# A change to a kernel

A Trainium2 kernel in raw Bass. Each change is traced through the code before it is run; then its result is given, and at the end why.

## The inputs

From the reference program:

~~~python
kernel_name = 'mk_gnn_preln_d2_gnn_r8_1e4cef'
~~~

The reference program's inputs, by name, type and shape:

~~~text
x: float32 [12500, 256]
src: int32 [212500]
dst: int32 [212500]
edge_type_16: int32 [212500]
edge_weight1: float32 [212500, 1]
L0_gnn_Wq: float32 [256, 256]
L0_gnn_bq: float32 [256]
L0_gnn_Wk: float32 [256, 256]
L0_gnn_bk: float32 [256]
L0_gnn_Wv: float32 [256, 256]
L0_gnn_bv: float32 [256]
L0_gnn_Wo: float32 [256, 256]
L0_gnn_bo: float32 [256]
L1_gnn_weight: float32 [16, 256, 256]
L1_gnn_gate_weight: float32 [16, 256, 1]
~~~

## The kernel

This version passes the check below. Parts that the changes do not touch are left out, as marked.

~~~python
import concourse.bass as bass
from concourse import mybir
from contextlib import ExitStack
F32 = mybir.dt.float32
F32R = mybir.dt.float32r
BF16 = mybir.dt.bfloat16
I32 = mybir.dt.int32
ALU = mybir.AluOpType
ACT = mybir.ActivationFunctionType
AX = mybir.AxisListType
P = 128
D = 256
C = D // P
H = 8
HD = D // H
R = 16
N = 12500
# ... lines 18 to 24 stand in the diff
LAST = BLOCKS - 1
LAST_B = -(-TAIL // P)
LAST_P = TAIL // LAST_B
# ... lines 28 to 31 left out
ROW = 2 * D + H
AGG = D + H
EPS = 1e-5
NEG = -3e38
TINY = 1e-30
QG = [4, 4, 4, 2]
T2 = -(-E // P)
TRIPLES = -(-T2 // 3)
GT = 12
GROUPS = -(-T2 // GT)
ROW_TILES = 2 * GT
LIST_ROWS = -(-T2 // ROW_TILES)
OFFSETS = ((0, 13), (4, 21), (11, 30))
HX = D + R
# ... lines 46 to 56 left out
def cleared_sems(nc, ctx):
    held = []
    def clear():
        nc.clear_and_free_semaphores(held)
        nc.all_engine_barrier()
    def sem(name):
        held.append(nc.alloc_semaphore(name))
        return held[-1]
    ctx.callback(clear)
    return sem
# ... lines 67 to 72 left out
def wait(eng, sem, value):
    if not isinstance(value, int) or value > 0:
        eng.wait_ge(sem, value)
# ... lines 76 to 80 left out
def groups_of(i):
    return [4, 4, 1] if i == LAST else QG
# ... lines 83 to 87 left out
def build(nc, x, src, dst, etype, eweight, wq, bq, wk, bk, wv, bv, wo, bo, wrel, wgate, out):
# ... lines 89 to 94 left out
    agg_rows = dram("agg_rows", [N + P, AGG], F32)
    x1_rows = dram("x1_rows", [N, D], F32)
    h_rows = dram("h_rows", [N, HX], F32)
    base_rows = dram("base_rows", [4, 2 * LIST_ROWS], F32)
    run_flags = dram("run_flags", [BLOCKS, 2 * P], F32)
    end_rows = dram("end_rows", [2, BLOCKS], I32)
    fault_rows = dram("fault_rows", [BLOCKS, 3], F32)
    max_rows = dram("max_rows", [N + P, H], F32)
    acc_rows = dram("acc_rows", [N + P, D], F32)
    with ExitStack() as whole:
        def keep(name, shape, dt=F32):
            return whole.enter_context(nc.sbuf_tensor(name, shape, dt))
# ... lines 107 to 114 stand in the diff
        uneven = keep("uneven", [P, 1], I32)
        with ExitStack() as first:
            def early(name, shape, dt=F32):
                return first.enter_context(nc.sbuf_tensor(name, shape, dt))
            src_idx = early("src_idx", [P, BLOCKS, B], I32)
            local = early("local", [P, BLOCKS, B])
            new_run = early("new_run", [P, BLOCKS, B])
            not_first = early("not_first", [P, BLOCKS, B])
            not_last = early("not_last", [P, BLOCKS, B])
            base = early("base", [P, BLOCKS], I32)
            is_last = early("is_last", [P, BLOCKS])
# ... lines 126 to 139 stand in the diff
        key_list = keep("key_list", [P, LIST_ROWS, ROW_TILES])
        weight_list = keep("weight_list", [P, LIST_ROWS, ROW_TILES])
        type_list = keep("type_list", [P, LIST_ROWS, ROW_TILES], BF16)
# ... lines 143 to 149 stand in the diff
                low_base, out)
# ... lines 151 to 159 stand in the diff
        def ps(name, shape, dt=F32):
            return ctx.enter_context(nc.psum_tensor(name, shape, dt))
        sem = cleared_sems(nc, ctx)
# ... lines 163 to 178 left out
        kv = [sb(f"kv_two{u}", [P, 2, 2 * D]) for u in range(2)]
# ... lines 180 to 244 left out
        def _(sp):
# ... lines 246 to 253 left out
            def store_kv(j):
# ... lines 255 to 257 left out
                if j < TWOS - 1:
                    sp.dma_start(two(kv_rows, j), kv[u][:, :, :]).then_inc(kv_out[u], 16)
                else:
                    sp.dma_start(kv_rows[row0(2 * j):row0(2 * j) + P, :], kv[u][:, 0, :]).then_inc(kv_out[u], 16)
                    sp.dma_start(kv_rows[N - P + OVER:N, :], kv[u][OVER:P, 1, :]).then_inc(kv_out[u], 16)
# ... lines 263 to 289 left out
            for u in range(2):
                stores = len(range(u, TWOS, 2)) + (1 if (TWOS - 1) % 2 == u else 0)
                sp.wait_ge(kv_out[u], 16 * stores)
# ... lines 293 to 299 stand in the diff
            def load_rows(tile, flat, landed):
                pool.dma_start(tile[0:FULL, :], flat[0:FULL * P * B].rearrange("(s e) -> s e", e=P * B)
                               ).then_inc(landed, 16)
                pool.dma_start(tile[FULL:BLOCKS, :].rearrange("s (p t) -> s p t", t=B)[:, 0:LAST_P, 0:LAST_B],
                               flat[FULL * P * B:E].rearrange("(s p t) -> s p t", s=1, t=LAST_B)).then_inc(landed, 16)
            pool.wait_ge(rows_set, 1)
            load_rows(dst_rows, dst, rows_in)
            last_of = dst[FULL * P * B:E].rearrange("(s p t) -> s p t", s=1, t=LAST_B)[:, :, LAST_B - 1:LAST_B]
# ... lines 308 to 311 left out
            load_rows(src_rows, src, src_in)
# ... lines 313 to 326 left out
            pool.dma_start(fault_rows[:, :], fault[:, :]).then_inc(scratch_out, 16)
            pool.wait_ge(scratch_out, 48)
            pool.dma_start(fault_row[0:1, :], fault_rows.rearrange("p j -> (p j)").unsqueeze(0)).then_inc(scratch_in, 16)
            pool.wait_ge(list_stores, 48)
        @block.scalar
        def _(act):
# ... lines 333 to 398 left out
        def _(pe):
# ... lines 400 to 414 left out
            def list_turned(r):
                rows, steps_of, _, out = turned_list(r)
# ... lines 417 to 440 left out
        def _(dve):
# ... lines 442 to 484 left out
            done = [0]
# ... lines 486 to 490 left out
            def runs(blocks):
# ... lines 492 to 511 left out
            def lists(n):
# ... lines 513 to 552 left out
                elif n == 10:
                    laid_all()
                    nc.vector.tensor_scalar(flags[:, :, :], flags[:, :, :], NEG, None, ALU.mult).then_inc(flags_got, 1)
# ... lines 556 to 586 left out
                elif n == 27:
                    dve.wait_ge(scratch_in, 48)
                    nc.vector.tensor_reduce(fault_max[:, :], fault_row[:, :], AX.X, ALU.max).then_inc(fault_got, 1)
# ... lines 590 to 595 left out
            for c in range(C):
                dve.wait_ge(w_hi_got, 2 * c + 2)
                nc.vector.tensor_tensor(heads_apart(w_lo[:, c, 0:D]), heads_inside(w_all[:, c, 0:D]),
                                        heads_apart(w_hi[:, c, 0:D].bitcast(F32)), ALU.subtract).then_inc(w_lo_got, 1)
                nc.vector.tensor_tensor(w_lo[:, c, D:2 * D], w_all[:, c, D:2 * D],
                                        w_hi[:, c, D:2 * D].bitcast(F32), ALU.subtract).then_inc(w_lo_got, 1)
# ... lines 602 to 623 left out
def attend(nc, hT_rows, kv_rows, run_flags, local_rows, agg_rows, ident, iota_row, iota_col, src_idx, local, new_run,
           not_first, not_last, base, is_last, carry_row, w_q, b_q, ones_row):
    with ExitStack() as ctx:
        def sb(name, shape, dt=F32):
# ... lines 628 to 636 stand in the diff
        local_wide = [sb(f"local_wide{u}", [P, P * B], BF16) for u in range(2)]
# ... lines 638 to 655 stand in the diff
        faded = sb("faded", [P, AGG])
        carry_hot = sb("carry_hot", [P, P])
# ... lines 658 to 660 left out
        q_ps = ps("q_ps", [P, D])
        list_ps = small_ps[0:H, 0:2 * P]
# ... lines 663 to 669 stand in the diff
        wide_in = [sem(f"wide_in{u}") for u in range(2)]
        agg_out = [sem(f"agg_out{u}") for u in range(RING)]
        tables_set = sem("tables_set")
        wide_got, oT_got, qe_put, prod_got = sem("wide_got"), sem("oT_got"), sem("qe_put"), sem("prod_got")
        dist_got, hot_got, starts_got = sem("dist_got"), sem("hot_got"), sem("starts_got")
# ... lines 675 to 686 stand in the diff
            def store(i):
                u = i % RING
                sp.wait_ge(sums_got, i + 1)
                if i > 0:
                    sp.wait_ge(agg_out[(i - 1) % RING], 16 * ((i - 1) // RING + 1))
                sp.nop(nofuse=True)
                sp.dma_start(agg_rows[bass.ds(firsts.pop(i), P), :], sums[u][:, :]).then_inc(agg_out[u], 16)
            def loads(i):
# ... lines 695 to 697 left out
                sp.dma_start(local_wide[v][:, :], local_rows[i:i + 1, :].broadcast_to([P, P * B])
                             ).then_inc(wide_in[v], 16)
                wait(sp, q_put, i - 1)
# ... lines 701 to 706 stand in the diff
                             run_flags[i:i + 1, :].broadcast_to([H, 2 * P])).then_inc(flags_in[v], 16)
# ... lines 708 to 715 stand in the diff
                sp.wait_ge(agg_out[u], 16 * len(range(u, BLOCKS, RING)))
# ... lines 717 to 724 stand in the diff
                        out=kv[u][:, t, 0:2 * D], out_offset=None, in_=kv_rows,
                        in_offset=bass.IndirectOffsetOnAxis(ap=src_idx[:, i, t:t + 1],
                                                            axis=0)).then_inc(kv_in[u][t // QG[0]], 16)
        @block.vector
        def _(dve):
            nc.vector.memset(one[:, :], 1.0).then_inc(tables_set, 1)
            for v in range(2):
                nc.vector.memset(starts[v][:, :], NEG).then_inc(tables_set, 1)
                nc.vector.memset(list_flags[v][:, :], NEG).then_inc(tables_set, 1)
            nc.vector.memset(list_fwd[:, :, :], 0.0).then_inc(tables_set, 1)
# ... lines 735 to 742 stand in the diff
                nc.vector.tensor_tensor(k, k, qe_ps[g % 2][:, 0:groups[g], :], ALU.mult).then_inc(prod_got, 1)
            def query_low(i):
                v = i % 2
                dve.wait_ge(q_hi_got, i + 1)
# ... lines 747 to 766 stand in the diff
                dve.wait_ge(flags_in[v], 16 * (i // 2 + 1))
                dve.wait_ge(list_put, i + 1)
                nc.vector.tensor_tensor_scan(list_fwd[:, v, :], list_flags[v][:, 0:2 * P], list_ps,
                                             list_fwd[:, 1 - v, 2 * P - 1:2 * P], ALU.add, ALU.max).then_inc(lfwd_got, 1)
                lmax = list_max[:, :, :].rearrange("h p j -> h (p j)")
                dve.wait_ge(lfwd_got, i + 1)
                nc.vector.tensor_tensor_scan(lmax[:, ::-1], list_flags[v][:, 1:2 * P + 1][:, ::-1],
                                             list_fwd[:, v, ::-1], 0.0, ALU.add, ALU.max).then_inc(lmax_got, 1)
                dve.wait_ge(lmax_got, i + 1)
                nc.vector.tensor_scalar(drop[:, :], list_fwd[:, 1 - v, 2 * P - 1:2 * P],
                                        list_max[:, 0, 0:1], 0.0, ALU.subtract, ALU.min).then_inc(drop_got, 1)
            def exponents(i):
                wide = [P, H, B]
                dve.wait_ge(back_put, i + 1)
                nc.vector.tensor_tensor(seg_first[:, :, :], back_ps[:, 0, :].unsqueeze(2).broadcast_to(wide),
# ... lines 782 to 798 stand in the diff
                    v = kv[u][:, rows, D:2 * D].rearrange("p t (d h) -> p t d h", h=H)
                    e = e_ps[:, :, rows].rearrange("p h t -> p t h").unsqueeze(2).broadcast_to([P, len(part), HD, H])
                    nc.vector.tensor_tensor(v, v, e, ALU.mult).then_inc(ev_got, 1)
            def carry(i):
                nc.vector.tensor_scalar(carry_hot[:, :], iota_row[:, :], carry_row[:, i:i + 1], is_last[:, i - 1:i],
                                        ALU.is_equal, ALU.mult)
                dve.wait_ge(fade_got, i + 1)
                dve.wait_ge(sums_got, i)
                nc.vector.tensor_tensor(
                    faded[:, :].rearrange("p (d h) -> p d h", h=H),
# ... lines 809 to 832 stand in the diff
        def _(act):
            def turned(i):
# ... lines 835 to 839 left out
                wait(act, qe_put, len(QG) * (i - 1))
                nc.scalar.activation(onehotT[v][:, :, :], local_wide[v][:, :].rearrange("n (t p) -> n t p", t=B), ACT.Relu,
                                     bias=one[:, 0:1], scale=-1.0).then_inc(oT_got, 1)
            def query_high(i):
                act.wait_ge(q_put, i + 1)
# ... lines 845 to 855 stand in the diff
                    last = nc.scalar.activation(onehot[v][:, t, :], iota_row[:, :], ACT.Abs,
                                                bias=local[:, i, t:t + 1], scale=-1.0)
                last.then_inc(dist_got, 1)
                act.wait_ge(dist_got, i + 1)
                n = columns_of(i)
# ... lines 861 to 866 stand in the diff
                u = i % RING
                act.wait_ge(agg_done, i + 1)
                wait(act, agg_out[u], 16 * (i // RING))
                nc.scalar.copy(sums[u][:, :], sum_ps[:, :]).then_inc(sums_got, 1)
            act.wait_ge(tables_set, TABLES)
# ... lines 872 to 889 stand in the diff
                v = i % 2
# ... lines 891 to 905 stand in the diff
                for t in halves_of(i)[half]:
                    last = nc.tensor.matmul(sum_ps[:, :], onehot[i % 2][:, t, :], kv[u][:, t, D:ROW], start=t == 0,
                                            stop=t == B - 1 and i == 0)
                if half == 0:
                    return
                if i > 0:
                    pe.wait_ge(carried_got, i)
                    last = nc.tensor.matmul(sum_ps[:, :], carry_hot[:, :], faded[:, :], start=False, stop=True)
# ... lines 914 to 920 stand in the diff
                pe.wait_ge(drop_got, i + 1)
                pe.nop(nofuse=True)
                nc.tensor.matmul(drop_ps, drop[:, 0:1].broadcast_to([H, P]), ident[0:H, 0:H], start=True, stop=True)
                nc.tensor.transpose(back_ps[:, 0, :], list_max[:, :, 0], ident[0:H, 0:H])
                nc.tensor.transpose(back_ps[:, 1, :], list_max[:, :, 1], ident[0:H, 0:H]).then_inc(back_put, 1)
            def queries(i):
                v = i % 2
                pe.wait_ge(hT_in[v], 16 * (i // 2 + 1))
# ... lines 929 to 961 stand in the diff
            return ctx.enter_context(nc.sbuf_tensor(name, shape, dt))
        def ps(name, shape, dt=F32):
            return ctx.enter_context(nc.psum_tensor(name, shape, dt))
        def sem(name):
            return ctx.enter_context(nc.semaphore(name))
# ... lines 967 to 969 left out
        part_rels = [slice(part * R // PARTS, (part + 1) * R // PARTS) for part in range(PARTS)]
        w_o = sb("w_o", [P, C, D])
        b_o = sb("b_o", [P, D])
        gate_w = sb("gate_w", [P, C, R])
        staged = [sb(f"w_staged{u}", [P, C, R // PARTS, D]) for u in range(2)]
# ... lines 975 to 1047 left out
        def _(sp):
            def load(k):
# ... lines 1050 to 1053 left out
                sp.dma_start(agg[u][:, :], agg_rows[row0(k):row0(k) + P, :]).then_inc(agg_in[u], 16)
# ... lines 1055 to 1058 left out
            def store_x1(k):
# ... lines 1060 to 1062 left out
                sp.dma_start(x1_rows[rows, :], tile).then_inc(tile_out[k % TURN], 16)
            def store_h(k):
# ... lines 1065 to 1068 left out
                sp.dma_start(h_rows[rows, :], tile).then_inc(tile_out[k % TURN], 16)
# ... lines 1070 to 1076 left out
            for k in range(3):
                load(k)
                if k == 0:
                    sp.dma_start(w_o[:, :, :], wo.rearrange("(c p) d -> p c d", p=P)).then_inc(consts_in, 16)
                    sp.dma_start(b_o[:, :], bo.partition_broadcast(P)).then_inc(consts_in, 16)
                    sp.dma_start(gate_w[:, :, :], wgate.rearrange("(c p) r -> p c r", p=P)).then_inc(consts_in, 16)
            for k in range(TILES + LAST_STEP):
# ... lines 1084 to 1093 left out
                if k == 14:
                    sp.wait_ge(ends_got, 1)
                    sp.nop(nofuse=True)
                    sp.dma_start(base_rows.rearrange("w (s b) -> s b w", b=2),
                                 firsts[:, :].rearrange("s (b w) -> s b w", w=4), allow_slow_non_contiguous=True
                                 ).then_inc(base_out, 16)
                if k == 20:
                    sp.wait_ge(base_out, 16)
                    for w in range(4):
                        sp.dma_start(first_of[32 * w:32 * w + 32, :], base_rows[w, :].partition_broadcast(32)
                                     ).then_inc(base_in, 16)
                    sp.dma_start(group_first[:, :], base_rows[0, :].partition_broadcast(P)).then_inc(base_in, 16)
            for u in range(TURN):
# ... lines 1107 to 1112 stand in the diff
                               flat[0:FULL_ROWS * ROW_TILES * P].rearrange("(s e) -> s e", e=ROW_TILES * P)
                               ).then_inc(lists_in, 16)
                pool.dma_start(tile[FULL_ROWS:LIST_ROWS, 0:REST],
                               flat[FULL_ROWS * ROW_TILES * P:E].rearrange("(s e) -> s e", s=1)).then_inc(lists_in, 16)
            pool.wait_ge(consts_in, 48)
            for k in range(TILES):
# ... lines 1119 to 1121 left out
                nc.gpsimd.tensor_tensor(xb[k % 4][:, :], xt[k % 3][:, :], b_o[:, :], ALU.add).then_inc(xb_got, 1)
        @block.vector
        def _(dve):
# ... lines 1125 to 1128 left out
            done = [0]
            def then(ins):
                done[0] += 1
                ins.then_inc(laid, 1)
            def laid_all():
                dve.wait_ge(laid, done[0])
            def attention(k):
# ... lines 1136 to 1142 left out
                nc.vector.tensor_tensor(
                    att[v][:, :].rearrange("p (d h) -> p d h", h=H),
                    agg[k % 3][:, 0:D].rearrange("p (d h) -> p d h", h=H),
                    inv[v][:, :].unsqueeze(1).broadcast_to([P, HD, H]), ALU.mult).then_inc(att_got, 1)
            def residual(k):
# ... lines 1148 to 1152 left out
                nc.vector.tensor_tensor(x1[k % TURN][:, :], o_ps[v][:, :], xb[k % 4][:, :], ALU.add).then_inc(x1_got, 1)
# ... lines 1154 to 1167 left out
            def weights_low(part):
                rels = part_rels[part]
                dve.wait_ge(w_hi_got, part + 1)
                nc.vector.tensor_tensor(w_lo[:, :, rels, :], staged[part % 2][:, :, :, :],
                                        w_hi[:, :, rels, :].bitcast(F32), ALU.subtract).then_inc(w_lo_got, 1)
# ... lines 1173 to 1269 left out
        def _(act):
# ... lines 1271 to 1319 left out
        def _(pe):
# ... lines 1321 to 1378 left out
def collect(nc, h_rows, x1_rows, iota_wide, w_hi, w_lo, src_list, key_list, weight_list, type_list, place, low_shift,
            low_base, out):
    with ExitStack() as ctx:
        def sb(name, shape, dt=F32):
            return ctx.enter_context(nc.sbuf_tensor(name, shape, dt))
        def ps(name, shape, dt=F32):
            return ctx.enter_context(nc.psum_tensor(name, shape, dt))
        def sem(name):
            return ctx.enter_context(nc.semaphore(name))
        iota_row = iota_wide[:, 0:P]
        widths = [R * (high - low) for low, high in OFFSETS]
        whole = R * OFFSETS[-1][1]
# ... lines 1391 to 1393 left out
        h_lo = [sb(f"hc_lo{u}", [P, 3, D], F32R) for u in range(2)]
        hot = [sb(f"hot{u}", [P, hot_at[2] + widths[2]], F32R) for u in range(2)]
# ... lines 1396 to 1402 stand in the diff
        product = sb("product", [P, D])
        put_at = sb("put_at", [P, P])
# ... lines 1405 to 1414 left out
        chosen_got, logit_got, gate_got, scale_got = sem("chosen_got"), sem("logit_got"), sem("gate_got"), sem("scale_got")
# ... lines 1416 to 1419 left out
        block = ctx.enter_context(nc.Block())
        SPAN = OFFSETS[-1][1]
# ... lines 1422 to 1438 left out
        def _(sp):
            def load(g):
# ... lines 1441 to 1444 left out
                sp.dma_start(x1[u][:, :], x1_rows[bass.ds(first, P), :]).then_inc(x1_in[u], 16)
# ... lines 1446 to 1462 left out
        def _(pool):
            for q in range(TRIPLES):
                wait(pool, lo_got, q - HRING + 1)
                pool.nop(nofuse=True)
                for t in range(3 * q, min(3 * q + 3, T2)):
                    pool.indirect_dma_start(
                        out=h_in[:, q % HRING, t % 3, :], out_offset=None, in_=h_rows,
                        in_offset=bass.IndirectOffsetOnAxis(ap=column(src_list, t), axis=0)).then_inc(h_here[q % HRING], 16)
        @block.vector
        def _(dve):
# ... lines 1473 to 1480 left out
            def choose(g):
# ... lines 1482 to 1485 left out
                wide = [P, GT, R]
                nc.vector.tensor_tensor(chosen[:, :, :], iota_row[:, 0:R].unsqueeze(1).broadcast_to(wide),
# ... lines 1488 to 1498 stand in the diff
                                        ).then_inc(scale_got, 1)
            def prepare(q):
                u, g = q % 2, q // 4
                wait(dve, s_put, q - 1)
                for t in range(3):
                    low, high = OFFSETS[t]
                    nc.vector.tensor_scalar(hot[u][:, hot_at[t]:hot_at[t] + widths[t]], iota_wide[:, R * low:R * high],
                                            column(key_list, 3 * q + t), None, ALU.is_equal)
                dve.wait_ge(hi_got, q + 1)
                for t in range(3):
                    n = 3 * q + t - GT * g
                    last = nc.vector.scalar_tensor_tensor(
                        h_lo[u][:, t, :], h_in[:, q % HRING, t, 0:D], scale[g % 2][:, n:n + 1],
                        h_hi[u][:, t, :].bitcast(F32), ALU.mult, ALU.subtract)
# ... lines 1513 to 1548 left out
        def _(act):
            def gates(g):
                act.wait_ge(logit_got, g + 1)
                wait(act, scale_got, g)
                nc.scalar.activation(gate[:, :], logit[:, :], ACT.Sigmoid).then_inc(gate_got, 1)
# ... lines 1554 to 1571 left out
            def take_sums(g):
                act.wait_ge(sum_put, g + 1)
                wait(act, result_got, g)
                nc.scalar.copy(sums[:, :], sum_ps[g % 2][:, 0:D]).then_inc(sums_got, 1)
# ... lines 1576 to 1591 left out
        def _(pe):
# ... lines 1593 to 1651 left out
    nc.vector.tensor_scalar(g["before"][:, :], iota_row[:, :], iota_col[:, 0:1], None, ALU.is_lt).then_inc(ready, 1)
# ... lines 1653 to 1669 left out
    nc.vector.tensor_tensor(g["earlier"][:, :], g["same"][:, :], g["before"][:, :], ALU.mult
                            ).then_inc(grouped, 1)
# ... lines 1672 to 1694 left out
    before = 16 * (whole + 1) * fills
# ... lines 1696 to 1700 left out
def attend_any(nc, sems, hT_rows, q_rows, w_q, b_q, ones_row, kv_rows, agg_rows, max_rows, irregular, ident, iota_row, iota_col, src_idx, local, base):
    with ExitStack() as ctx:
        def sb(name, shape, dt=F32):
            return ctx.enter_context(nc.sbuf_tensor(name, shape, dt))
        def sem(name):
            return sems[name]
        g = group_tiles(sb, "_a")
        dst_all = sb("dst_all_a", [P, COLUMNS])
        kv = sb("kv_a", [P, 2 * D])
# ... lines 1710 to 1712 left out
        score = sb("score_a", [P, H])
# ... lines 1714 to 1728 left out
        q_ps = ctx.enter_context(nc.psum_tensor("q_ps_a", [P, D], F32))
        ready, filled, kv_in, q_in, max_in, acc_in = (sem("any_ready"), sem("any_filled"), sem("any_kv_in"),
# ... lines 1731 to 1734 left out
        put = sem("any_put")
# ... lines 1736 to 1739 left out
        def _(pool):
# ... lines 1741 to 1773 left out
        def _(dve):
            with dve.If(dve.value_load(irregular[0:1, 0:1], min_val=0, max_val=1) > 0):
                group_setup(nc, g, dst_all, local, base, iota_row, iota_col, ready)
                nc.vector.memset(blank[:, :], 0.0).then_inc(ready, 1)
                nc.vector.memset(lowest[:, :], NEG).then_inc(ready, 1)
                dve.wait_ge(ready, 6)
                wide = [P, H, P]
                with dve.Fori(0, TILES) as i:
                    dve.wait_ge(put, i + 1)
                    dve.nop(nofuse=True)
                    nc.vector.tensor_copy(qf[:, :], q_ps[:, :]).then_inc(q_taken, 1)
                def body(k):
                    group_column(nc, dve, k, g, dst_all, grouped, written, put, TILES, 3, src_idx, ident, spread_ps)
                    dve.wait_ge(q_in, 16 * (TILES + k) + 16)
                    dve.wait_ge(kv_in, 16 * k + 16)
                    nc.vector.tensor_tensor(prod[:, :], qf[:, :], kv[:, 0:D], ALU.mult).then_inc(weighed, 1)
                    dve.wait_ge(weighed, WEIGH_STEPS * k + 1)
                    nc.vector.tensor_reduce(score[:, :], prod[:, :].rearrange("p (h d) -> p h d", h=H), AX.X,
                                            ALU.add).then_inc(weighed, 1)
# ... lines 1793 to 1799 left out
                    dve.wait_ge(put, TILES + 3 * k + 2)
# ... lines 1801 to 1804 left out
                    nc.vector.tensor_reduce(group_max[:, :], masked[:, :, :], AX.X, ALU.max).then_inc(weighed, 1)
# ... lines 1806 to 1826 left out
                    dve.wait_ge(put, TILES + 3 * k + 3)
                    nc.vector.tensor_tensor(acc[:, :], acc[:, :], sum_ps[:, :], ALU.add).then_inc(weighed, 1)
# ... lines 1829 to 1831 left out
        def _(act):
            with act.If(act.value_load(irregular[0:1, 0:1], min_val=0, max_val=1) > 0):
                def body(k):
                    act.wait_ge(weighed, WEIGH_STEPS * k + 9)
                    nc.scalar.activation(exps[:, :, :], args[:, :, :], ACT.Exp).then_inc(exps_got, 1)
# ... lines 1837 to 1839 left out
        def _(pe):
            with pe.If(pe.value_load(irregular[0:1, 0:1], min_val=0, max_val=1) > 0):
                pe.wait_ge(ready, 6)
                with pe.Fori(0, TILES) as i:
                    pe.wait_ge(q_in, 16 * i + 16)
# ... lines 1845 to 1851 stand in the diff
                                     ).then_inc(put, 1)
                    pe.wait_ge(weighed, WEIGH_STEPS * k + 3)
# ... lines 1854 to 1857 left out
                    last.then_inc(put, 1)
                    pe.wait_ge(weighed, WEIGH_STEPS * k + 11)
                    nc.tensor.matmul(sum_ps[:, :], g["same"][:, :], vals[:, :], start=True, stop=True
                                     ).then_inc(put, 1)
                columns(pe, body)
            pe.nop(nofuse=True)
def collect_any(nc, sems, h_rows, x1_rows, acc_rows, src, dst, etype, eweight, uneven, ident, iota_row, iota_col, w_hi, w_lo,
                out):
    with ExitStack() as ctx:
        def sb(name, shape, dt=F32):
            return ctx.enter_context(nc.sbuf_tensor(name, shape, dt))
        def ps(name, shape, dt=F32):
            return ctx.enter_context(nc.psum_tensor(name, shape, dt))
        def sem(name):
            return sems[name]
# ... lines 1873 to 1879 left out
        chosen = sb("chosen_c", [P, R])
        picked = sb("picked_c", [P, R])
        logit = sb("logit_c", [P, 1])
# ... lines 1883 to 1904 left out
        put = sem("any_put_c")
# ... lines 1906 to 1908 left out
        def _(pool):
            with pool.If(pool.value_load(uneven[0:1, 0:1], min_val=0, max_val=1) > 0):
# ... lines 1911 to 1931 left out
                def finish(i):
# ... lines 1933 to 1935 left out
                    pool.dma_start(x1[:, :], x1_rows[bass.ds(row0(i), P), :]).then_inc(h_in, 16)
# ... lines 1937 to 1946 left out
        def _(dve):
            with dve.If(dve.value_load(uneven[0:1, 0:1], min_val=0, max_val=1) > 0):
                nc.vector.memset(g["ones"][:, :], 1.0).then_inc(ready, 1)
                nc.vector.tensor_scalar(g["before"][:, :], iota_row[:, :], iota_col[:, 0:1], None, ALU.is_lt
                                        ).then_inc(ready, 1)
# ... lines 1952 to 2003 left out
        def _(act):
# ... lines 2005 to 2014 left out
        def _(pe):
# ... lines 2016 to 2056 left out
~~~

## The check

Each version is built for the chip and then run in the instruction-level simulator with its race detector on. The run must end, and the outputs must be finite and agree with the reference within bounds. A version can fail by a data race, a semaphore race, a deadlock, NaN or inf, wrong values, a read of memory that it has not written, or a refusal by the build. The simulator fills memory that was never written with NaN and refuses most reads of bytes that still belong to an earlier tile.

## Change 1, to the kernel above

~~~diff
--- before.py
+++ after.py
@@ -18,7 +18,8 @@
 E = 212500
 B = 14
 PAIRS = B // 2
-RING = 3
+RING = 4
+KV_RING = 4
 BLOCKS = -(-E // (P * B))
 FULL = E // (P * B)
 TAIL = E - FULL * P * B
@@ -107,8 +108,7 @@
         any_sems = {name: whole.enter_context(nc.semaphore(name)) for name in ANY_SEMS}
         list_sems = {name: whole.enter_context(nc.semaphore(name)) for name in LIST_SEMS}
         ident = keep("ident", [P, P])
-        iota_wide = keep("iota_wide", [P, R * OFFSETS[-1][1]])
-        iota_row = iota_wide[:, 0:P]
+        iota_row = keep("iota_row", [P, P])
         iota_col = keep("iota_col", [P, 1])
         eps = keep("eps", [P, 1])
         irregular = keep("irregular", [P, 1], I32)
@@ -126,14 +126,15 @@
             carry_row = early("carry_row", [P, BLOCKS])
             w_q = early("w_q", [P, C, D])
             b_q = early("b_q", [1, D])
-            ones_row = early("ones_row", [1, P])
+            ones_row = early("ones_row", [1, 1])
             project(nc, list_sems, x, src, dst, wq, bq, wk, bk, wv, bv, hT_rows, kv_rows, run_flags, local_rows, end_rows,
-                    fault_rows, ident, iota_wide, iota_col, eps, src_idx, local, new_run, not_first, not_last, base, is_last,
+                    fault_rows, ident, iota_row, iota_col, eps, src_idx, local, new_run, not_first, not_last, base, is_last,
                     carry_row, irregular, w_q, b_q, ones_row)
             attend(nc, hT_rows, kv_rows, run_flags, local_rows, agg_rows, ident, iota_row, iota_col, src_idx, local, new_run,
                    not_first, not_last, base, is_last, carry_row, w_q, b_q, ones_row)
             attend_any(nc, any_sems, hT_rows, q_rows, w_q, b_q, ones_row, kv_rows, agg_rows, max_rows, irregular, ident,
                        iota_row, iota_col, src_idx, local, base)
+        iota_wide = keep("iota_wide", [P, R * OFFSETS[-1][1]])
         w_hi = keep("w_hi", [P, C, R, D], F32R)
         w_lo = keep("w_lo", [P, C, R, D], F32R)
         src_list = keep("src_list", [P, LIST_ROWS, ROW_TILES], I32)
@@ -143,7 +144,7 @@
         place = keep("place", [P, 2 * LIST_ROWS])
         low_shift = keep("low_shift", [P, 2 * LIST_ROWS])
         low_base = keep("low_base", [P, 2 * LIST_ROWS], I32)
-        hidden(nc, x, agg_rows, src, dst, etype, eweight, wo, bo, wgate, wrel, x1_rows, h_rows, base_rows, ident, iota_row,
+        hidden(nc, x, agg_rows, src, dst, etype, eweight, wo, bo, wgate, wrel, x1_rows, h_rows, base_rows, ident, iota_wide,
                iota_col, eps, irregular, uneven, w_hi, w_lo, src_list, key_list, weight_list, type_list, place, low_shift,
                low_base)
         collect(nc, h_rows, x1_rows, iota_wide, w_hi, w_lo, src_list, key_list, weight_list, type_list, place, low_shift,
@@ -151,9 +152,8 @@
         collect_any(nc, any_sems, h_rows, x1_rows, acc_rows, src, dst, etype, eweight, uneven, ident, iota_row, iota_col,
                     w_hi, w_lo, out)
 def project(nc, sems, x, src, dst, wq, bq, wk, bk, wv, bv, hT_rows, kv_rows, run_flags, local_rows, end_rows, fault_rows,
-            ident, iota_wide, iota_col, eps, src_idx, local, new_run, not_first, not_last, base, is_last, carry_row, irregular,
+            ident, iota_row, iota_col, eps, src_idx, local, new_run, not_first, not_last, base, is_last, carry_row, irregular,
             w_q, b_q, ones_row):
-    iota_row = iota_wide[:, 0:P]
     with ExitStack() as ctx:
         def sb(name, shape, dt=F32):
             return ctx.enter_context(nc.sbuf_tensor(name, shape, dt))
@@ -293,7 +293,7 @@
                 sp.wait_ge(hT_out[u], 16 * stores)
         @block.gpsimd
         def _(pool):
-            pool.iota(iota_wide[:, :], [[1, R * OFFSETS[-1][1]]], base=0, channel_multiplier=0,
+            pool.iota(iota_row[:, :], [[1, P]], base=0, channel_multiplier=0,
                       allow_small_or_imprecise_dtypes=True).then_inc(consts, 1)
             pool.iota(iota_col[:, :], [[0, 1]], base=0, channel_multiplier=1,
                       allow_small_or_imprecise_dtypes=True).then_inc(consts, 1)
@@ -628,9 +628,8 @@
             return ctx.enter_context(nc.sbuf_tensor(name, shape, dt))
         def ps(name, shape, dt=F32):
             return ctx.enter_context(nc.psum_tensor(name, shape, dt))
-        def sem(name):
-            return ctx.enter_context(nc.semaphore(name))
-        kv = [sb(f"kvg{u}", [P, B, ROW]) for u in range(RING)]
+        sem = cleared_sems(nc, ctx)
+        kv = [sb(f"kvg{u}", [P, B, ROW]) for u in range(KV_RING)]
         hT_win = [sb(f"hT_win{u}", [P, P, C]) for u in range(2)]
         q_win = [sb(f"q_win{u}", [P, 2 * D], F32R) for u in range(2)]
         onehot = [sb(f"onehot{u}", [P, B, P]) for u in range(2)]
@@ -638,18 +637,15 @@
         onehotT = [sb(f"onehotT{u}", [P, B, P], F32R) for u in range(2)]
         one = sb("one", [P, 1])
         minus_row = sb("minus_row", [P, 1])
-        score = sb("score", [P, H, B])
+        score = [sb(f"score{u}", [P, H, B]) for u in range(2)]
         starts = [sb(f"starts{u}", [P, H * B + 1]) for u in range(2)]
         run_fwd = sb("run_fwd", [P, H * B])
-        run_max = sb("run_max", [P, H * B])
+        run_max = [sb(f"run_max{u}", [P, H * B]) for u in range(2)]
         list_flags = [sb(f"list_flags{u}", [H, 2 * P + 1]) for u in range(2)]
         list_fwd = sb("list_fwd", [H, 2, 2 * P])
         list_max = sb("list_max", [H, P, 2])
         seg_first = sb("seg_first", [P, H, B])
         seg_last = sb("seg_last", [P, H, B])
-        seg_two = sb("seg_two", [P, H, B])
-        seg_all = sb("seg_all", [P, H, B])
-        arg = sb("arg", [P, H, B])
         drop = sb("drop", [H, 1])
         fade = sb("fade", [P, H])
         sums = [sb(f"sums{u}", [P, AGG]) for u in range(RING)]
@@ -663,7 +659,7 @@
         back_ps = small_ps[:, 256:272].rearrange("p (j h) -> p j h", j=2)
         drop_ps = small_ps[:, 288:288 + H]
         e_ps = small_ps[:, 304:304 + H * B].rearrange("p (h t) -> p h t", h=H)
-        kv_in = [[sem(f"kv_in{u}_{g}") for g in range(len(QG))] for u in range(RING)]
+        kv_in = [[sem(f"kv_in{u}_{g}") for g in range(len(QG))] for u in range(KV_RING)]
         hT_in = [sem(f"hT_in{u}") for u in range(2)]
         q_put, q_hi_got, q_lo_got = sem("q_put"), sem("q_hi_got"), sem("q_lo_got")
         flags_in = [sem(f"flags_in{u}") for u in range(2)]
@@ -675,12 +671,13 @@
         fwd_got, run_got = sem("fwd_got"), sem("run_got")
         list_put, lfwd_got, lmax_got = sem("list_put"), sem("lfwd_got"), sem("lmax_got")
         drop_got, back_put = sem("drop_got"), sem("back_put")
-        segs_got, arg_got = sem("segs_got"), sem("arg_got")
+        segs_got = sem("segs_got")
         exp_got, fade_got, ev_got = sem("exp_got"), sem("fade_got"), sem("ev_got")
         agg_done, sums_got = sem("agg_done"), sem("sums_got")
         carried_got = sem("carried_got")
         block = ctx.enter_context(nc.Block())
         TABLES = 7
+        LAG = 2
         @block.sync
         def _(sp):
             firsts = {}
@@ -701,6 +698,8 @@
                 sp.nop(nofuse=True)
                 firsts[i] = sp.value_load(base[0:1, i:i + 1], min_val=0, max_val=N)
                 sp.dma_start(hT_win[v][:, :, :], hT_rows[:, bass.ds(firsts[i], P), :]).then_inc(hT_in[v], 16)
+            def load_flags(i):
+                v = i % 2
                 wait(sp, lmax_got, i - 1)
                 sp.nop(nofuse=True)
                 sp.dma_start(list_flags[v][:, 0:2 * P],
@@ -708,8 +707,11 @@
             sp.wait_ge(tables_set, TABLES)
             for i in range(BLOCKS):
                 loads(i)
+                if i > 0:
+                    load_flags(i - 1)
                 if i >= RING:
                     store(i - RING)
+            load_flags(LAST)
             for i in range(BLOCKS - RING, BLOCKS):
                 store(i)
             for u in range(RING):
@@ -717,8 +719,8 @@
         @block.gpsimd
         def _(pool):
             for i in range(BLOCKS):
-                u = i % RING
-                wait(pool, agg_done, i - 2)
+                u = i % KV_RING
+                wait(pool, agg_done, i - KV_RING + 1)
                 pool.nop(nofuse=True)
                 for t in range(columns_of(i)):
                     pool.indirect_dma_start(
@@ -735,8 +737,8 @@
             nc.vector.tensor_scalar(minus_row[:, :], iota_col[:, :], -1.0, None, ALU.mult).then_inc(tables_set, 1)
             dve.wait_ge(tables_set, TABLES)
             def product(i, g):
-                u = i % RING
-                dve.wait_ge(kv_in[u][g], 16 * (QG[g] * (i // RING) + groups_of(i)[g]))
+                u = i % KV_RING
+                dve.wait_ge(kv_in[u][g], 16 * (QG[g] * (i // KV_RING) + groups_of(i)[g]))
                 dve.wait_ge(qe_put, len(QG) * i + g + 1)
                 groups = groups_of(i)
                 k = kv[u][:, sum(groups[:g]):sum(groups[:g + 1]), 0:D]
@@ -747,20 +749,20 @@
                 nc.vector.tensor_tensor(q_win[v][:, D:2 * D], q_ps[:, :], q_win[v][:, 0:D].bitcast(F32), ALU.subtract
                                         ).then_inc(q_lo_got, 1)
             def run_maxima(i):
-                u = i % RING
+                u = i % KV_RING
                 n = columns_of(i)
                 dve.wait_ge(prod_got, len(QG) * i + len(groups_of(i)))
                 if n < B:
-                    nc.vector.memset(score[:, :, n:B], NEG)
-                nc.vector.tensor_reduce(score[:, :, 0:n], kv[u][:, 0:n, 0:D].rearrange("p t (h d) -> p h t d", h=H), AX.X,
+                    nc.vector.memset(score[i % 2][:, :, n:B], NEG)
+                nc.vector.tensor_reduce(score[i % 2][:, :, 0:n], kv[u][:, 0:n, 0:D].rearrange("p t (h d) -> p h t d", h=H), AX.X,
                                         ALU.add).then_inc(fwd_got, 1)
-                flat = score[:, :, :].rearrange("p h t -> p (h t)")
+                flat = score[i % 2][:, :, :].rearrange("p h t -> p (h t)")
                 dve.wait_ge(starts_got, i + 1)
                 dve.wait_ge(fwd_got, 2 * i + 1)
                 nc.vector.tensor_tensor_scan(run_fwd[:, :], starts[i % 2][:, 0:H * B], flat, 0.0, ALU.add,
                                              ALU.max).then_inc(fwd_got, 1)
                 dve.wait_ge(fwd_got, 2 * i + 2)
-                nc.vector.tensor_tensor_scan(run_max[:, ::-1], starts[i % 2][:, 1:H * B + 1][:, ::-1], run_fwd[:, ::-1],
+                nc.vector.tensor_tensor_scan(run_max[i % 2][:, ::-1], starts[i % 2][:, 1:H * B + 1][:, ::-1], run_fwd[:, ::-1],
                                              0.0, ALU.add, ALU.max).then_inc(run_got, 1)
             def borders(i):
                 v = i % 2
@@ -782,17 +784,17 @@
                                         not_first[:, i:i + 1, :].broadcast_to(wide), ALU.add).then_inc(segs_got, 1)
                 nc.vector.tensor_tensor(seg_last[:, :, :], back_ps[:, 1, :].unsqueeze(2).broadcast_to(wide),
                                         not_last[:, i:i + 1, :].broadcast_to(wide), ALU.add).then_inc(segs_got, 1)
-                dve.wait_ge(segs_got, 4 * i + 2)
-                nc.vector.tensor_tensor(seg_two[:, :, :], seg_first[:, :, :], seg_last[:, :, :],
+                dve.wait_ge(segs_got, 5 * i + 2)
+                nc.vector.tensor_tensor(seg_first[:, :, :], seg_first[:, :, :], seg_last[:, :, :],
                                         ALU.max).then_inc(segs_got, 1)
-                dve.wait_ge(segs_got, 4 * i + 3)
-                nc.vector.tensor_tensor(seg_all[:, :, :], seg_two[:, :, :],
-                                        run_max[:, :].rearrange("p (h t) -> p h t", h=H), ALU.max).then_inc(segs_got, 1)
-                dve.wait_ge(segs_got, 4 * i + 4)
-                nc.vector.tensor_tensor(arg[:, :, :], score[:, :, :], seg_all[:, :, :],
-                                        ALU.subtract).then_inc(arg_got, 1)
+                dve.wait_ge(segs_got, 5 * i + 3)
+                nc.vector.tensor_tensor(seg_last[:, :, :], seg_first[:, :, :],
+                                        run_max[i % 2][:, :].rearrange("p (h t) -> p h t", h=H), ALU.max).then_inc(segs_got, 1)
+                dve.wait_ge(segs_got, 5 * i + 4)
+                nc.vector.tensor_tensor(seg_first[:, :, :], score[i % 2][:, :, :], seg_last[:, :, :],
+                                        ALU.subtract).then_inc(segs_got, 1)
             def weigh(i):
-                u = i % RING
+                u = i % KV_RING
                 dve.wait_ge(exp_got, i + 1)
                 for part in halves_of(i):
                     rows = slice(part[0], part[-1] + 1)
@@ -809,24 +811,25 @@
                     sums[(i - 1) % RING][:, :].rearrange("p (d h) -> p d h", h=H),
                     fade[:, :].unsqueeze(1).broadcast_to([P, AGG // H, H]), ALU.mult).then_inc(carried_got, 1)
             query_low(0)
-            for i in range(BLOCKS + 1):
+            for i in range(BLOCKS + LAG):
+                done = i - LAG
                 if i < BLOCKS:
                     product(i, 0)
-                if i > 0:
-                    borders(i - 1)
+                if done >= 0:
+                    borders(done)
                 if i < BLOCKS:
                     product(i, 1)
                 if i < LAST:
                     query_low(i + 1)
-                if i > 0:
-                    exponents(i - 1)
+                if done >= 0:
+                    exponents(done)
                 if i < BLOCKS:
                     for g in range(2, len(groups_of(i))):
                         product(i, g)
-                if i > 0:
-                    weigh(i - 1)
-                if i > 1:
-                    carry(i - 1)
+                if done >= 0:
+                    weigh(done)
+                if done >= 1:
+                    carry(done)
                 if i < BLOCKS:
                     run_maxima(i)
         @block.scalar
@@ -845,11 +848,11 @@
                 wait(act, qe_put, len(QG) * (i - 1))
                 nc.scalar.copy(q_win[i % 2][:, 0:D], q_ps[:, :]).then_inc(q_hi_got, 1)
             def exponentials(i):
-                act.wait_ge(arg_got, i + 1)
+                act.wait_ge(segs_got, 5 * i + 5)
                 nc.scalar.activation(fade[:, :], drop_ps, ACT.Exp).then_inc(fade_got, 1)
-                nc.scalar.activation(kv[i % RING][:, :, 2 * D:ROW].rearrange("p t h -> p h t"), arg[:, :, :],
+                nc.scalar.activation(kv[i % KV_RING][:, :, 2 * D:ROW].rearrange("p t h -> p h t"), seg_first[:, :, :],
                                      ACT.Exp)
-                nc.scalar.activation(e_ps, arg[:, :, :], ACT.Exp).then_inc(exp_got, 1)
+                nc.scalar.activation(e_ps, seg_first[:, :, :], ACT.Exp).then_inc(exp_got, 1)
             def one_hots(i):
                 v = i % 2
                 for t in range(columns_of(i)):
@@ -861,6 +864,7 @@
                 nc.scalar.activation(onehot[v][:, 0:n, :], onehot[v][:, 0:n, :], ACT.Relu, bias=one[:, 0:1],
                                      scale=-1.0).then_inc(hot_got, 1)
             def run_starts(i):
+                wait(act, run_got, i - 1)
                 nc.scalar.copy(starts[i % 2][:, 0:H * B].rearrange("p (h t) -> p h t", h=H),
                                new_run[:, i:i + 1, :].broadcast_to([P, H, B])).then_inc(starts_got, 1)
             def take_sums(i):
@@ -872,18 +876,19 @@
             turned(0)
             run_starts(0)
             query_high(0)
-            for i in range(BLOCKS + 1):
+            for i in range(BLOCKS + LAG):
+                done = i - LAG
                 if i < LAST:
                     query_high(i + 1)
                     turned(i + 1)
-                if i > 0:
-                    exponentials(i - 1)
+                if done >= 0:
+                    exponentials(done)
                 if i < LAST:
                     run_starts(i + 1)
-                if i < BLOCKS:
-                    one_hots(i)
-                if i > 0:
-                    take_sums(i - 1)
+                if 0 <= i - 1 < BLOCKS:
+                    one_hots(i - 1)
+                if done >= 0:
+                    take_sums(done)
         @block.tensor
         def _(pe):
             def expand_q(i, g):
@@ -891,15 +896,14 @@
                 if g == 0:
                     pe.wait_ge(q_lo_got, i + 1)
                     pe.wait_ge(oT_got, i + 1)
-                if g != 1 or i == 1:
-                    wait(pe, prod_got, len(QG) * i + g - 1)
+                wait(pe, prod_got, len(QG) * i + g - 1)
                 for t in range(groups_of(i)[g]):
                     for part in range(2):
                         last = nc.tensor.matmul(qe_ps[g % 2][:, t, :], onehotT[v][:, sum(QG[:g]) + t, :],
                                                 q_win[v][:, part * D:(part + 1) * D], start=part == 0, stop=part == 1)
                 last.then_inc(qe_put, 1)
             def add_tiles(i, half):
-                u = i % RING
+                u = i % KV_RING
                 if half == 0:
                     pe.wait_ge(hot_got, i + 1)
                 pe.wait_ge(ev_got, 2 * i + half + 1)
@@ -914,7 +918,8 @@
                 last.then_inc(agg_done, 1)
             def list_transposes(i):
                 pe.wait_ge(run_got, i + 1)
-                runs = run_max[:, :].rearrange("p (h t) -> p h t", h=H)
+                wait(pe, drop_got, i)
+                runs = run_max[i % 2][:, :].rearrange("p (h t) -> p h t", h=H)
                 nc.tensor.transpose(list_ps[:, 0::2], runs[:, :, 0], ident[:, :])
                 nc.tensor.transpose(list_ps[:, 1::2], runs[:, :, B - 1], ident[:, :]).then_inc(list_put, 1)
             def back_transposes(i):
@@ -929,33 +934,31 @@
                 wait(pe, q_lo_got, i)
                 for c in range(C):
                     nc.tensor.matmul(q_ps[:, :], hT_win[v][:, :, c], w_q[:, c, :], start=c == 0, stop=False)
-                nc.tensor.matmul(q_ps[:, :], ones_row[:, :], b_q[:, :], start=False, stop=True).then_inc(q_put, 1)
+                nc.tensor.matmul(q_ps[:, :], ones_row[:, 0:1].broadcast_to([1, P]), b_q[:, :], start=False, stop=True).then_inc(q_put, 1)
             queries(0)
             expand_q(0, 0)
             expand_q(0, 1)
             queries(1)
-            for i in range(BLOCKS + 1):
+            for i in range(BLOCKS + LAG):
+                done = i - LAG
                 if i < BLOCKS:
                     expand_q(i, 2)
-                if i > 0:
-                    back_transposes(i - 1)
+                if 0 <= i - 1 < BLOCKS:
+                    list_transposes(i - 1)
+                if done >= 0:
+                    back_transposes(done)
                 if i < LAST:
                     expand_q(i, 3)
                 if i < LAST:
                     expand_q(i + 1, 0)
-                if i > 0:
-                    add_tiles(i - 1, 0)
-                if i == LAST:
-                    list_transposes(i)
-                if i > 0:
-                    add_tiles(i - 1, 1)
-                if i < LAST:
-                    list_transposes(i)
+                if done >= 0:
+                    add_tiles(done, 0)
+                    add_tiles(done, 1)
                 if i < LAST:
                     expand_q(i + 1, 1)
                 if i < LAST - 1:
                     queries(i + 2)
-def hidden(nc, x, agg_rows, src, dst, etype, eweight, wo, bo, wgate, wrel, x1_rows, h_rows, base_rows, ident, iota_row,
+def hidden(nc, x, agg_rows, src, dst, etype, eweight, wo, bo, wgate, wrel, x1_rows, h_rows, base_rows, ident, iota_wide,
            iota_col, eps, irregular, uneven, w_hi, w_lo, src_list, key_list, weight_list, type_list, place, low_shift, low_base):
     with ExitStack() as ctx:
         def sb(name, shape, dt=F32):
@@ -1107,6 +1110,8 @@
                 sp.wait_ge(tile_out[u], 32 * len(range(u, TILES, TURN)))
         @block.gpsimd
         def _(pool):
+            pool.iota(iota_wide[:, :], [[1, R * OFFSETS[-1][1]]], base=0, channel_multiplier=0,
+                      allow_small_or_imprecise_dtypes=True)
             pool.wait_ge(pads_set, 4)
             for tile, flat in ((dst_l, dst), (type_l, etype), (src_l, src), (weight_l, eweight)):
                 pool.dma_start(tile[0:FULL_ROWS, :],
@@ -1396,7 +1401,6 @@
         s_hi = [sb(f"s_hi{u}", [P, C, R, P], F32R) for u in range(2)]
         s_lo = [sb(f"s_lo{u}", [P, C, R, P], F32R) for u in range(2)]
         chosen = sb("chosen", [P, GT, R])
-        picked = sb("picked", [P, GT, R])
         logit = sb("logit", [P, GT])
         gate = sb("gate", [P, GT])
         scale = [sb(f"scale{u}", [P, GT]) for u in range(2)]
@@ -1488,11 +1492,11 @@
                                         group_columns(type_list, g).unsqueeze(2).broadcast_to(wide), ALU.is_equal
                                         ).then_inc(chosen_got, 1)
                 dve.wait_ge(chosen_got, 2 * g + 1)
-                nc.vector.tensor_tensor(picked[:, :, :], chosen[:, :, :],
+                nc.vector.tensor_tensor(chosen[:, :, :], chosen[:, :, :],
                                         h_in[:, b:b + 4, :, D:HX].rearrange("p s t r -> p (s t) r"), ALU.mult
                                         ).then_inc(chosen_got, 1)
                 dve.wait_ge(chosen_got, 2 * g + 2)
-                nc.vector.tensor_reduce(logit[:, :], picked[:, :, :], AX.X, ALU.add).then_inc(logit_got, 1)
+                nc.vector.tensor_reduce(logit[:, :], chosen[:, :, :], AX.X, ALU.add).then_inc(logit_got, 1)
             def scales(g):
                 dve.wait_ge(gate_got, g + 1)
                 nc.vector.tensor_tensor(scale[g % 2][:, :], gate[:, :], group_columns(weight_list, g), ALU.mult
@@ -1845,7 +1849,7 @@
                     pe.nop(nofuse=True)
                     for c in range(C):
                         nc.tensor.matmul(q_ps[:, :], hT[:, :, c], w_q[:, c, :], start=c == 0, stop=False)
-                    nc.tensor.matmul(q_ps[:, :], ones_row[:, :], b_q[:, :], start=False, stop=True).then_inc(put, 1)
+                    nc.tensor.matmul(q_ps[:, :], ones_row[:, 0:1].broadcast_to([1, P]), b_q[:, :], start=False, stop=True).then_inc(put, 1)
                 def body(k):
                     pe.wait_ge(grouped, GROUP_STEPS * k + 3)
                     nc.tensor.matmul(spread_ps[:, :], g["ones"][:, :], g["diag"][:, :], start=True, stop=True
~~~

### Trace

1. Hunks in order.
 - `RING = 4`, new `KV_RING = 4`: slots of `sums`/`agg_out` and of `kv`/`kv_in`.
 - `iota_wide` is split: an early `iota_row` [128,128] filled in `project`, and a late `iota_wide` [128,480] filled by an added Pool iota in `hidden`.
 - `ones_row` becomes [1,1], broadcast in two matmuls.
 - `attend` takes semaphores from `cleared_sems`.
 - `score` and `run_max` get two slots; `seg_two`, `seg_all`, `arg` and `arg_got` go; `segs_got` counts five per block.
 - The flag loads move to `load_flags`, one trip later.
 - Gather wait becomes `agg_done >= i - KV_RING + 1`.
 - Vector, Scalar and Tensor loops run with `LAG = 2`; `list_transposes` moves and gains a `drop_got` wait; `run_starts` gains a `run_got` wait; `expand_q` always waits on `prod_got`.
 - `collect` loses `picked`; `chosen` is multiplied in place.

2. Space in `attend`, in bytes per partition. BLOCKS = 119.
 - Kept: 512 + 512 + 4·4 = 1040.
 - Early: five tiles of 119·14·4 = 6664 give 33320; three of 476 give 1428; `w_q` 2048, `b_q` 1024, `ones_row` 4. Sum 37824.
 - `kv` 4·29120 = 116480; `hT_win` 2048; `q_win` 4096; `onehot` 14336; `local_wide` 7168; `onehotT` 14336. Sum 158464.
 - The rest: `one` and `minus_row` 8, `score` 896, `starts` 904, `run_fwd` 448, `run_max` 896, `list_flags` 2056, `list_fwd` 2048, `list_max` 1024, the two segs 896, `drop` 4, `fade` 32, `sums` 4224, `faded` 1056, `carry_hot` 512. Sum 15004.
 - Total 212332. The Trainium skill's SBUF page gives 224 − 16 = 208 KiB, 212992. If each tile were rounded to 32 bytes the total would rise by 468 to 212800, still under. It fits narrowly; the allocator's rounding is not printed.

3. Can a gather overwrite a live `kv` slot? Gather 4 waits `agg_done >= 1`, so `add_tiles(0,1)` has finished; gather 118 (slot 2) waits 115, so block 114 is done. `product(118,2)` waits `16*(4*29+1)`: blocks 2 to 114 in steps of four are 29 full rounds, and the last group has one column. The counts agree.

4. `sums` with four slots: `take_sums(4)` waits `agg_out[0] >= 16`, which is `store(0)`. SP issues that in trip 4, after `loads(4)` and `load_flags(3)`. `load_flags(3)` needs `lmax_got >= 2`, borders 0 and 1, from vector trips 2 and 3. No cycle.

5. A middle trip i for deadlock. Vector: `product(i,0)`, `borders(i-2)`, `product(i,1)`, `query_low(i+1)`, `exponents(i-2)`, further products, `weigh(i-2)`, `carry(i-2)`, `run_maxima(i)`. Tensor: `expand_q(i,2)`, `list_transposes(i-1)`, `back_transposes(i-2)`, `expand_q(i,3)`, `expand_q(i+1,0)`, both `add_tiles(i-2)`, `expand_q(i+1,1)`, `queries(i+2)`.
 `borders(i-2)` needs `list_put` i−1, from Tensor trip i−1, and flags issued in SP trip i−1. `list_transposes(i-1)` needs `run_got` i (previous vector trip) and `drop_got` i−1 (`borders(i-2)`, ahead of `exponents(i-2)`). `exponents(i-2)` then gets `back_put`. `expand_q(i+1,1)` needs `prod_got` 4(i+1), all products of i, none of which needs that expansion. `queries(i+2)` needs `loads(i+2)`, behind `load_flags(i)` with `lmax_got >= i-1`, which is borders through i−2. Each arrow points to earlier work.

6. First and last trips. At trip 1 the `drop_got` wait is 0 and skipped. `load_flags(118)` follows the SP loop; `list_transposes(118)` and `one_hots(118)` run in trip 119; `borders(118)` in trip 120. Complete.

7. `onehot[v]` has two slots, and `one_hots` has no printed wait on its readers. At Scalar trip i it writes block i−1 over block i−3. `take_sums(i-3)` ran in trip i−1 behind `agg_done >= i-2`. That line closes it.

8. `small_ps` holds `list_ps`, `back_ps`, `drop_ps` and `e_ps` in one bank, so accesses by different engines must not overlap. `list_transposes(m)` waits `run_got` m+1, which follows `weigh(m-2)`'s reads of `e_ps`, and `drop_got` m, which follows the scan of `list_ps` in `borders(m-1)`. The next access by Vector, `exponents(m-1)`, waits `back_put` m, later on Tensor. Scalar reads `drop_ps` and writes `e_ps` only after `segs_got` 5i+5. While `weigh(i)` reads, the next Tensor write here is `list_transposes(i+2)`, held by `run_maxima(i+2)`. No overlap is left.
 Between `list_transposes(m)` and its scan comes a `start=True` matmul into `drop_ps`. On trn2 that clears bits over the bank, not data, so `list_ps` survives.

9. `carry(d)` writes `carry_hot` before its `sums_got` wait. Is `add_tiles(d-1,1)` still reading? `exponents(d)` waited `back_put` d+1, and `back_transposes(d)` follows that matmul on Tensor, whose matmuls complete in order. Ordered. `sum_ps` restarts only after `ev_got`, behind `exponentials(d)`, itself behind `take_sums(d-1)` on Scalar.

10. In-place segs: ops 1 and 2, wait 5i+2, op 3 to `seg_first`; wait 5i+3, op 4 to `seg_last`; wait 5i+4, op 5 to `seg_first`; Scalar waits 5i+5. The next overwrite follows `weigh(i)` and its `exp_got`. `score[i%2]` and `run_max[i%2]` were last read by `exponents(i-2)`, and `weigh(i-2)`'s wait on `exp_got`, behind Scalar's wait on `segs_got`, covers those reads ahead of `run_maxima(i)`; `run_max[i%2]` was also read by the transpose before `back_put`. `run_starts(i+1)` waits `run_got` i, so its slot is free.

11. Clearing: `kv_in`, `hT_in`, `flags_in` and `agg_out` all have waits covering their final increments, and the callback runs after the block's exit, with a barrier following the clear.

12. `chosen`: the product waits 2g+1 and the reduction 2g+2; the next comparison follows that reduction through `logit_got`, `gates(g)` on Scalar and `gate_got`, which `scales(g)` waits for on Vector before the next `choose`. `ones_row` broadcast is a step-0 stationary operand over one partition, the form `drop[:, 0:1].broadcast_to` takes; contraction stays 1 and output [128,256].

13. `iota_wide` is written in `hidden` without an increment. Its printed reader is `prepare` in the following block; besides the block's end, later Pool adds signal `xb_got`, whose wait is in left-out lines. `hidden`'s body no longer receives `iota_row`; any use there, or of a wide `ones_row` in `project`, is in lines left out.

14. No fault follows from the printed lines. The riskiest new access is `list_transposes` writing the shared `small_ps` bank early, closed by `wait(pe, drop_got, i)` with `run_got`. The remaining doubt is the narrow space and unprinted uses. The forecast is a pass.

Verdict before the run: it passes the check (chance of passing: 84 in 100).

### Result

The version passed the check.

## Why change 1 passed

A near version failed with a data race:

~~~text
PsumBankConflict: PSUM bank conflict (core 0): DVE READ(qe_ps1) and the earlier PE WRITE(qe_ps1) both use PSUM bank 2, partitions 0-31, and nothing orders them: the earlier instruction is PE instruction #891 and engine DVE is only synchronized with PE instructions through #879.
Prior Instruction I-21297 :  PE Matmult out=[dt.float32@qe_ps1_set+256:[[1024, 128], [1, 256]]] in=[dt.float32r@q_win0_set+256:[[512, 128], [1, 256]], dt.float32r@onehotT0_set+640:[[1792, 128], [1, 128]]] start_tensor_calc=False stop_tensor_calc=True tile_size=(128, 128) tile_position=(0, 0) 
[cut]
~~~

From that version to this one:

~~~diff
--- before.py
+++ after.py
@@ -897,6 +897,5 @@
                     pe.wait_ge(q_lo_got, i + 1)
                     pe.wait_ge(oT_got, i + 1)
-                if g != 1 or i == 1:
-                    wait(pe, prod_got, len(QG) * i + g - 1)
+                wait(pe, prod_got, len(QG) * i + g - 1)
                 for t in range(groups_of(i)[g]):
                     for part in range(2):
~~~

The tightest place is `qe_ps[1]`, which groups 1 and 3 share. `expand_q(i+1, 1)` overwrites what `product(i, 3)` reads, so it must wait for four products of each block through i. The unconditional `wait(pe, prod_got, len(QG) * i + g - 1)` asks for exactly that.

The near version kept `if g != 1 or i == 1:`. In the earlier kernel, `list_transposes(i)` (for `run_got`) and `add_tiles(i - 1, ...)` (for `ev_got`) stood before `expand_q(i + 1, 1)`, and both signals follow block i's products. With `LAG = 2`, trip 1 has `done` = -1 and no `add_tiles`, and `list_transposes(0)` waits only for `run_got` 1. `expand_q(2, 0)` waits for 7 products; `product(1, 3)` is the eighth. From trip 2, `ev_got` from `weigh(done)` covers it.

The message fits. `onehotT0_set+640` is tile 5 of an even block, and `q_win0_set+256` is part 1. From #879, the last of `expand_q(1, 3)`, 8 matmuls of `expand_q(2, 0)` and 4 of `expand_q(2, 1)` give #891. The reader is thus very likely `product(1, 3)`. The rule comes from the message and the Trainium skill's PSUM page: engines sharing a bank and quadrant need ordering.

The trace in hindsight. The outcome was right, but the deciding place was only touched. Step 5 quotes "`expand_q(i+1,1)` needs `prod_got` 4(i+1), all products of i", the correct value, yet uses it only to exclude deadlock. No step asks what happens to `qe_ps[1]` without that wait, and step 14 ranks `small_ps` as riskiest.

No step's conclusion is false here. Step 13 is incomplete: it names only `prepare` as the printed reader of `iota_wide`, but `choose` reads it too, through `iota_row = iota_wide[:, 0:P]` in `collect`; it runs in the same following block, so the argument stands. The 212332 bytes, the 29 gather rounds, the `segs_got` counts and the trip numbers recount correctly.

Step 13 rested on left-out lines. The pass settles, for the simulator, its doubts about `iota_wide` and `ones_row`, and step 2's doubt about allocator rounding. The near version's conflict was not run on a chip; the PSUM page says such overlaps raise an error and return wrong data.

To carry over. When a pipeline's lag grows, check each conditionally skipped wait against the waits that stood in for it, in the first trips where the lagged work is absent. Do this per shared PSUM bank, naming the last reader.
